# A change to a kernel

A Trainium2 kernel in raw Bass. Each change is traced through the code before it is run; then its result is given, and at the end why.

## The inputs

From the reference program:

~~~python
kernel_name = 'mk_macaron_d2_jaxref_r8_6435d7'
~~~

The reference program's inputs, by name, type and shape:

~~~text
L0_attn_x: float32 [8, 256, 128]
L0_attn_Wq: float32 [4, 128, 128]
L0_attn_bq: float32 [4, 128]
L0_attn_Wk: float32 [4, 128, 128]
L0_attn_bk: float32 [4, 128]
L0_attn_Wv: float32 [4, 128, 128]
L0_attn_bv: float32 [4, 128]
L0_attn_Wo: float32 [4, 128, 128]
L0_attn_bo: float32 [4, 128]
L0_attn_ln1_s: float32 [4, 128]
L0_attn_ln1_b: float32 [4, 128]
L0_attn_W1: float32 [4, 128, 512]
L0_attn_b1: float32 [4, 512]
L0_attn_W2: float32 [4, 512, 128]
L0_attn_b2: float32 [4, 128]
L0_attn_ln2_s: float32 [4, 128]
L0_attn_ln2_b: float32 [4, 128]
L0_ffn_router_w: float32 [8, 128]
L0_ffn_experts_bias: float32 [8]
L0_ffn_w1: float32 [8, 128, 256]
L0_ffn_w3: float32 [8, 128, 256]
L0_ffn_w2: float32 [8, 256, 128]
L0_ffn_sw1: float32 [1, 128, 256]
L0_ffn_sw3: float32 [1, 128, 256]
L0_ffn_sw2: float32 [1, 256, 128]
L1_attn_W_attn: float32 [128, 384]
L1_attn_b_attn: float32 [384]
L1_attn_W_proj: float32 [128, 128]
L1_attn_b_proj: float32 [128]
L1_ffn_gate_w: float32 [8, 128]
L1_ffn_w1: float32 [8, 128, 512]
L1_ffn_w2: float32 [8, 512, 128]
~~~

## The kernel

This version passes the check below. Parts that the changes do not touch are left out, as marked.

~~~python
from contextlib import ExitStack
import concourse.bass as bass
from concourse import mybir
F32 = mybir.dt.float32
# ... lines 5 to 10 stand in the diff
P = 128
SEQS, SEQ = 8, 256
TOK = SEQS * SEQ
TB = 512
NTB = TOK // TB
TILES = TOK // P
TPB = TB // P
SPB = TB // SEQ
EXP = 8
# ... lines 20 to 29 left out
EPS_OUT, EPS_IN, EPS_Z = 1e-5, 1e-6, 1e-6
NEG = -1e30
LAG0, RING0 = 4, 6
# ... lines 33 to 35 left out
ALL0 = NTB * UNITS0
# ... lines 37 to 45 left out
COL_RW = COL_BP + 1
COL_GW = COL_RW + EXP
NPAR = COL_GW + EXP
PARTS, ROW_MAX = 3, 24
SCALE = float(HD) ** -0.5
# ... lines 51 to 56 stand in the diff
              "sq2", "ln2", "exp2"]
# ... lines 58 to 71 left out
class Steps:
    def __init__(self, eng, sem):
        self.eng, self.sem, self.base, self.n = eng, sem, 0, 0
    def did(self, ins):
        self.n += 1
        ins.then_inc(self.sem, 1)
        return self.base + self.n
    def wait(self, mark=None):
        self.eng.wait_ge(self.sem, self.base + self.n if mark is None else mark)
# ... lines 81 to 90 left out
def f32(ap):
    return ap.bitcast(F32)
def macaron(nc, a, const, out):
    es = ExitStack()
    with es:
        def sem(name):
            return es.enter_context(nc.semaphore(name))
# ... lines 98 to 100 left out
        class Region:
            def __init__(self, at):
                self.at = at
            def __call__(self, name, shape, dt=F32):
                n = 2 if dt == BF16 else 4
                for s in shape[1:]:
                    n *= s
                t = nc.alloc_sbuf_tensor_at(name, shape, dt, offset=self.at)
                self.at += (n + 31) // 32 * 32
                assert self.at <= top + slab_bytes, (name, self.at - top)
                return t
        top = (top + 31) // 32 * 32
        sb = Region(top)
        xr = sb("xr", [P, TOK])
        z = sb("z", [P, TOK])
        yt_at = sb.at
        z_hi = sb("z_hi", [P, TOK], F32R)
        z_lo = sb("z_lo", [P, TOK], F32R)
        par = sb("par", [P, NPAR])
        ident = sb("ident", [P, P])
        centre = sb("centre", [P, P])
        mean_w = sb("mean_w", [P, P])
        ident_b = sb("ident_b", [P, P], BF16)
        bias_e = sb("bias_e", [P, EXP])
        iota_e = sb("iota_e", [P, EXP])
# ... lines 126 to 135 stand in the diff
        w0_raw = Region(sb.at)("w0_raw", [P, EXP + 1, W0])
        hid_at = sb.at
        hid = sb("hid", [P, FT, TB])
        wb = Region(sb.at)("wb", [P, NBLK, WB])
# ... lines 140 to 166 left out
        at = Region(h1.at)
# ... lines 168 to 204 left out
        aa = Region(h1_start)
# ... lines 206 to 209 left out
        wvp_lo = aa("wvp_lo", [P, 2, P], F32R)
        bst = aa("bst", [P, 2, HG])
        bstm = aa("bstm", [P, 2, HG])
        stk = [aa("stk0", [P, 2, HG, TB], F32R), Region(oht_at)("stk1", [P, 2, HG, TB], F32R)]
# ... lines 214 to 219 stand in the diff
        mneg = aa("mneg", [P, 2, 2, 2, HEADS])
        mT = aa("mT", [2 * HEADS, TB], F32R)
        ot = aa("ot", [P, HG, SEQ])
        orec = aa("orec", [P, 2, HEADS])
# ... lines 224 to 230 left out
        ps = es.enter_context(nc.psum_tensor("ps", [P, 8, TB], F32))
        OUT0 = (4, 5, 6, 7)
# ... lines 233 to 239 left out
        def last0(tb):
# ... lines 241 to 252 stand in the diff
            return t[:, tb * TB:(tb + 1) * TB] if isinstance(tb, int) else t[:, bass.ds(tb * TB, TB)]
# ... lines 254 to 268 left out
        ln_in = sem("ln_in")
        xc_ready, sq_ready = sem("xc_ready"), sem("sq_ready")
# ... lines 271 to 276 stand in the diff
        lg_ready, e21_ready, e21_in = sem("lg_ready"), sem("e21_ready"), sem("e21_in")
# ... lines 278 to 288 left out
        xt_ps, xtf_done, xth_done, xt_done = sem("xt_ps"), sem("xtf_done"), sem("xth_done"), sem("xt_done")
        sc_ready, sub_done, sce_done, prb_ready = sem("sc_ready"), sem("sub_done"), sem("sce_done"), sem("prb_ready")
# ... lines 291 to 297 left out
        wqkT_done, wst_done, cmask_done, vaug_ready = sem("wqkT_done"), sem("wst_done"), sem("cmask_done"), sem("vaug_ready")
# ... lines 299 to 403 left out
        def _(pe):
            def norm_parts(u0, src, busy=()):
                def xc(tb):
# ... lines 407 to 410 left out
                    pe.matmul(ps[:, BANK_XC + tb, :], centre[:], src(tb), start=True, stop=True).then_inc(xc_ready, 1)
                def var(tb):
                    pe.wait_ge(sq_ready, u0 + tb + 1)
                    if tb >= 2:
                        pe.wait_ge(log_done, u0 + tb - 1)
# ... lines 416 to 425 left out
                        var(tb)
# ... lines 427 to 432 stand in the diff
                    pe.wait_ge(z_ready, u0 + tb + 1)
                    for t in range(tb * TPB, (tb + 1) * TPB):
                        ins = pe.matmul(ps[:, LG_BANK, t * EXP:(t + 1) * EXP], z[:, t * P:(t + 1) * P],
                                        par[:, COL_RW:COL_RW + EXP], start=True, stop=True)
                    if tb == NTB - 1:
                        ins.then_inc(lg_ready, 1)
                def weights():
                    pe.wait_ge(cw_ready, call + 1)
                    pe.transpose(ps[:, CW_BANK, 0:P], cwc[:].rearrange("p e t -> p (e t)"), ident[:]).then_inc(cwT_ps, 1)
                def up(n):
                    tb, e, j = unit0(n)
                    if n >= 2:
                        pe.wait_ge(prod_done, U + n - 1)
                    if call == 0 and j == 0 and (e > 0 or n == 0) and tb == 0:
                        if e <= 4:
                            pe.wait_ge(w0_split, e + 1)
                        else:
                            pe.wait_ge(w0_low, e - 4)
                    for b, c in ((0, 0), (2, H0)):
                        w = slice(c + j * P, c + (j + 1) * P)
                        ins = mm3(pe, ps[:, b + n % 2, :], w0_hi[:, e, w], w0_lo[:, e, w], blk(z_hi, tb), blk(z_lo, tb))
                    ins.then_inc(gu_ready, 1)
                def down(n):
# ... lines 456 to 458 left out
                        pe.wait_ge(cwT_ready, call + 1)
# ... lines 460 to 467 stand in the diff
                    up(n)
                    if n >= LAG0:
                        down(n - LAG0)
                    if n == LAG0 + 1:
# ... lines 472 to 477 stand in the diff
                def centred(t, bank, n, b):
                    if b < 0:
                        pe.wait_ge(a0_in, t + 1)
                        src = blk(xr, t)
# ... lines 482 to 484 left out
                    pe.matmul(ps[:, bank, :], centre[:], src, start=True, stop=True).then_inc(a0_matmul[t], 1)
                def variance(t, bank, n, b):
                    pe.wait_ge(a0_scalar[t], S0(f"sq{n}", b))
                    pe.matmul(ps[:, bank, :], mean_w[:], ln_sq[:, t, :], start=True, stop=True).then_inc(a0_matmul[t], 1)
                def qkv(t, b, n):
                    w = wb[:, b, (1, 0, 2)[n] * P:(1, 0, 2)[n] * P + P]
                    pe.matmul(ps[:, (A0_K, A0_Q, A0_V)[n], :], w, blk(z, t), start=True, stop=True).then_inc(a0_matmul[t], 1)
# ... lines 492 to 494 left out
                def up(t, bank, b, k):
                    pe.wait_ge(a0_vector[t], V0("z1", b))
                    pe.matmul(ps[:, bank, :], wb[:, b, (4 + k) * P:(5 + k) * P], blk(z, t),
                              start=True, stop=True).then_inc(a0_matmul[t], 1)
# ... lines 499 to 503 left out
                for period in range(PERIODS):
# ... lines 505 to 543 left out
                    if rc:
                        centred(rc[0], A0_XC1, 1, rc[1])
# ... lines 546 to 553 stand in the diff
                    ins = pe.transpose(ps[:, X1[0], n * P:(n + 1) * P], wa_raw[:, n * P:(n + 1) * P], ident[:])
                ins.then_inc(wa_ps, 1)
            def attn1_weights():
                pe.wait_ge(wqkT_done, 1)
                for n, bank in enumerate((X1[1], Y1[0])):
                    pe.matmul(ps[:, bank, :], wqkT[:, n, :], rope[:, 0:HG * P], start=True, stop=True)
                    for hg in range(HG):
                        ins = pe.matmul(ps[:, Y1[1], n * HG + hg:n * HG + hg + 1], rope[:, hg * P:(hg + 1) * P],
                                        par[:, COL_BA + n:COL_BA + n + 1], start=True, stop=True)
                ins.then_inc(wa_ps, 1)
            def ffn1(call, ln):
# ... lines 565 to 576 stand in the diff
                pe.wait_ge(prb_ready, call + 1)
                for half in range(2):
                    ins = pe.transpose(ps[0:SEQS * EXP, PT1, half * P:(half + 1) * P],
                                       prb[:, half, :, :].rearrange("p n e -> p (n e)"), ident[:])
                ins.then_inc(pT_ready, 1)
                pe.wait_ge(top_ready, call + 1)
                for n, t in enumerate((gates, gidx_f)):
# ... lines 584 to 592 stand in the diff
                def gather(n):
                    pe.wait_ge(oh_done, n0 + n + 1)
                    pe.wait_ge(xt_done, NTB * call + n // SPB + 1)
                    if n < 2:
                        pe.wait_ge(xth_done, NTB * call + NTB)
# ... lines 598 to 604 left out
                def up(g):
                    half, e, p = unit1(g)
                    if e == 0 and p == 0:
                        pe.wait_ge(xg_done, n0 + (half + 1) * HALF1)
                    if half == 0 and p == 0:
                        pe.wait_ge(w1_lo_done, call * EXP + e + 1)
                    if g >= 2:
                        pe.wait_ge(gelu_done, G0 + g - 1)
                    x = slice(e * TB + half * SEQ, e * TB + (half + 1) * SEQ)
                    for f in range(2):
                        w = slice((2 * p + f) * P, (2 * p + f + 1) * P)
                        ins = mm3(pe, ps[:, H1[g % 2], f * SEQ:(f + 1) * SEQ], w1_hi[:, e, w], w1_lo[:, e, w], xg_hi[:, x], xg_lo[:, x])
                    ins.then_inc(h_ready, 1)
# ... lines 618 to 679 left out
                    down(g)
# ... lines 681 to 692 stand in the diff
                def project_in(tb, quad):
                    bank = 4 * quad
                    for k in range(4 * quad, 4 * quad + 4):
                        hg, n = divmod(k, 2)
                        w = slice(hg * P, (hg + 1) * P)
                        mm3(pe, ps[:, bank + k % 4, :], wst_hi[:, n, w], wst_lo[:, n, w], blk(z_hi, tb), blk(z_lo, tb)).then_inc(qk_ready, 1)
# ... lines 699 to 748 left out
                def values(tb):
                    mm3(pe, ps[:, 0, :], wvp_hi[:, 0, :], wvp_lo[:, 0, :], blk(z_hi, tb), blk(z_lo, tb)).then_inc(v_ready, 1)
# ... lines 751 to 755 left out
                def turn(tb):
                    pe.wait_ge(yo_done, SPB * (tb + 1))
                    for q in range(TPB):
                        ins = pe.transpose(ps[:, 2, q * P:(q + 1) * P], yo[:, tb % 2, q, :], ident[:])
                    ins.then_inc(turn_ready, 1)
# ... lines 761 to 771 stand in the diff
                        if s % SPB == 0:
                            pe.wait_ge(vaug_done, tb + 1)
                            if tb >= 2:
                                pe.wait_ge(ln_in, u0 + NTB + tb - 1)
# ... lines 776 to 796 left out
                    if s + 1 < SEQS:
                        pe.wait_ge(max_done, 3 * (s + 1) + 2)
# ... lines 799 to 804 stand in the diff
                        else:
# ... lines 806 to 825 left out
                    if s % SPB == 1:
# ... lines 827 to 834 left out
                        if tb + 1 < NTB:
# ... lines 836 to 843 stand in the diff
                for q in range(TPB):
                    ins = pe.transpose(ps[:, XT_BANKS[t], q * P:(q + 1) * P], x_tok[:, t * TPB + q, :], ident[:])
# ... lines 846 to 848 left out
            layer_norm(NTB * LN_FFN0, lambda tb: blk(xr, tb))
            pe.wait_ge(par_loaded, 16 * (len(PAR_NAMES) + 6))
            pe.transpose(ps[:, XT_BANKS[0], 0:NPAR], prow[:], ident[0:NPAR, 0:NPAR])
            pe.matmul(ps[:, XT_BANKS[0], P:P + EXP], ones_row[:], be_row[:], start=True, stop=True).then_inc(par_ready, 1)
# ... lines 853 to 864 stand in the diff
                for q in range(TPB):
                    ins = pe.transpose(ps[:, t, q * P:(q + 1) * P], xr[:, t * TB + q * P:t * TB + (q + 1) * P], ident[:])
                ins.then_inc(outT_ready, 1)
        @block.scalar
        def _(act):
            own = Steps(act, act_step)
            def norm_parts(u0, which, halves=True):
                def sq(tb):
                    act.wait_ge(xc_ready, u0 + tb + 1)
                    act.activation(ln_sq[:, tb, :], ps[:, BANK_XC + tb, :], ACT.Square).then_inc(sq_ready, 1)
                def log(tb):
                    act.wait_ge(var_ready, u0 + tb + 1)
                    act.activation(ln_rs[:, tb, :], ps[:, BANK_VAR + tb % 2, :], ACT.Ln, bias=eps[:, which:which + 1]).then_inc(log_done, 1)
                def exp(tb):
                    act.activation(ln_rs[:, tb, :], ln_rs[:, tb, :], ACT.Exp, scale=-0.5).then_inc(rs_ready, 1)
                def high(tb):
                    act.wait_ge(y_done, NTB * HALVED.index(u0 // NTB) + tb + 1)
                    act.copy(blk(z_hi, tb), blk(z, tb)).then_inc(zh_done, 1)
                def rest(made=0, loaded=False):
# ... lines 884 to 894 left out
                    act.wait_ge(log_done, u0 + NTB)
# ... lines 896 to 900 left out
                    if halves:
                        high(NTB - 1)
# ... lines 903 to 911 stand in the diff
                        act.wait_ge(prod_done, U + n - 1)
                    act.activation(fs[:, n % 2, :], ps[:, n % 2, :], ACT.Silu).then_inc(silu_done, 1)
                def high(n):
# ... lines 915 to 920 left out
                    act.copy(fh[:, n % RING0, :], fp[:, n % RING0, :]).then_inc(fhi_done, 1)
# ... lines 922 to 924 left out
                def weights():
                    act.wait_ge(cwT_ps, call + 1)
                    act.copy(cwT[:], ps[:, CW_BANK, 0:P]).then_inc(cwT_ready, 1)
                def split_high(e):
                    act.wait_ge(w0_loaded[2], 16 * W0_LOADS[2])
# ... lines 930 to 935 stand in the diff
                        high(n - 1)
                    if n == LAG0 + 1:
                        weights()
# ... lines 939 to 944 stand in the diff
                def square(t, bank, n, b):
                    act.wait_ge(a0_matmul[t], M0(f"xc{n}", b))
                    act.activation(ln_sq[:, t, :], ps[:, bank, :], ACT.Square).then_inc(a0_scalar[t], 1)
                def root(t, n, b):
                    act.wait_ge(a0_matmul[t], M0(f"var{n}", b))
                    which = 0 if b < 0 else 1
                    act.activation(ln_rs[:, t, :], ps[:, A0_VAR, :], ACT.Ln, bias=eps[:, which:which + 1]).then_inc(a0_scalar[t], 1)
                    act.wait_ge(a0_scalar[t], S0(f"ln{n}", b))
                    act.activation(ln_rs[:, t, :], ln_rs[:, t, :], ACT.Exp, scale=-0.5).then_inc(a0_scalar[t], 1)
# ... lines 954 to 979 left out
                for period in range(PERIODS):
# ... lines 981 to 1007 left out
                    if rc:
# ... lines 1009 to 1014 stand in the diff
                act.activation(sce[:], sce[:], ACT.Exp).then_inc(sce_done, 1)
                def turned(tb):
# ... lines 1017 to 1020 left out
                    act.copy(xtf[:, tb % 2, :], ps[:, XT1[tb], :]).then_inc(xtf_done, 1)
                    act.copy(xt_hi[:, tb * TPB:(tb + 1) * TPB, :], ps[:, XT1[tb], :].rearrange("p (q d) -> p q d", d=P)).then_inc(xth_done, 1)
                def split_high(e):
                    act.wait_ge(w1_loaded[e % (EXP // 2)], 16 * (2 * call + e // (EXP // 2) + 1))
                    act.copy(w1_hi[:, e, :], w1_raw[:, e % (EXP // 2), :]).then_inc(w1_hi_done, 1)
                def gathered(n):
# ... lines 1027 to 1029 left out
                    act.copy(xgf[:, n % 2, :], ps[:, Y1[n % 2], :]).then_inc(xgf_done, 1)
# ... lines 1031 to 1059 left out
                for g in range(2 * UNITS1):
# ... lines 1061 to 1067 left out
                    else:
                        if call == 0 and k == 3:
                            attn1_high()
                        if k in (5, 8, 11, 14):
# ... lines 1072 to 1079 stand in the diff
                        act.wait_ge(qk_ready, tb * 2 * HG + k + 1)
# ... lines 1081 to 1084 left out
                def maxima(s):
                    act.wait_ge(m_ready, s + 1)
                    act.copy(mT[:, s % SPB * SEQ:(s % SPB + 1) * SEQ], ps[0:2 * HEADS, 6, 0:SEQ]).then_inc(mT_done, 1)
# ... lines 1088 to 1092 left out
                def stacked(s):
                    act.wait_ge(o_ready, s + 1)
                    act.copy(ot[:].rearrange("p h t -> p (h t)"), ps[:, 4:6, :].rearrange("p g t -> p (g t)")).then_inc(ot_done, 1)
                def values(tb):
                    act.wait_ge(v_ready, tb + 1)
                    act.activation(vT[:], ps[:, 0, :], ACT.Identity, bias=par[:, COL_BA + 2:COL_BA + 3]).then_inc(vT_done, 1)
# ... lines 1099 to 1105 stand in the diff
                    if 0 <= s < SEQS:
# ... lines 1107 to 1117 left out
                    if s % SPB == 1:
                        if tb + 1 < NTB:
# ... lines 1120 to 1126 stand in the diff
                act.copy(xr[:, t * TB:(t + 1) * TB], ps[:, XT_BANKS[t], :]).then_inc(ln_in, 1)
            act.wait_ge(const_ready, 1)
# ... lines 1129 to 1140 stand in the diff
                act.copy(z[:, t * TB:(t + 1) * TB], ps[:, t, :]).then_inc(out_copied, 1)
        @block.vector
        def _(dve):
            own = Steps(dve, dve_step)
            def halves(hi, lo, src):
                own.did(dve.tensor_copy(hi, src))
                own.wait()
                return dve.tensor_tensor(lo, src, f32(hi), ALU.subtract)
            def layer_norm(u0):
                def normal(tb):
                    dve.wait_ge(rs_ready, u0 + tb + 1)
                    dve.tensor_tensor(blk(z, tb), ps[:, BANK_XC + tb, :], ln_rs[:, tb, :], ALU.mult).then_inc(y_done, 1)
                    dve.wait_ge(y_done, zh0 + tb + 1)
                def low(tb):
                    dve.wait_ge(zh_done, zh0 + tb + 1)
                    dve.tensor_tensor(blk(z_lo, tb), blk(z, tb), f32(blk(z_hi, tb)), ALU.subtract).then_inc(z_ready, 1)
                zh0 = NTB * HALVED.index(u0 // NTB)
                for tb in range(NTB):
                    normal(tb)
# ... lines 1160 to 1169 stand in the diff
                full = [P, TILES, EXP]
                def best():
# ... lines 1172 to 1174 left out
                    own.wait()
                    for t in range(TILES):
                        own.did(dve.max(mx[:, t, :], lg[:, t, :]))
                    own.wait()
                    dve.tensor_tensor(e21[:], mx[:, :, 0], mx[:, :, 1], ALU.subtract).then_inc(e21_in, 1)
# ... lines 1180 to 1182 left out
                def choose():
                    own.wait()
# ... lines 1185 to 1195 left out
                    own.wait()
                    dve.tensor_tensor(cwc[:].rearrange("p e t -> p t e"), oh1[:], oh2[:], ALU.add).then_inc(cw_ready, 1)
                def product(n):
# ... lines 1199 to 1202 left out
                    dve.tensor_tensor(f, fs[:, n % 2, :], ps[:, 2 + n % 2, :], ALU.mult).then_inc(prod_done, 1)
                def weigh(n):
# ... lines 1205 to 1208 left out
                    dve.tensor_tensor(f, f, cwb[:, x % CW_RING, :], ALU.mult).then_inc(weighed, 1)
                def add(tb):
                    dve.wait_ge(w2_done, U + last0(tb) + 1)
                    dve.scalar_tensor_tensor(out=blk(xr, tb), in0=ps[:, OUT0[tb], :], scalar=0.5, in1=blk(xr, tb),
                                             op0=ALU.mult, op1=ALU.add).then_inc(out_done, 1)
# ... lines 1214 to 1220 stand in the diff
                product(2)
# ... lines 1222 to 1224 left out
                for n in range(4, ALL0):
# ... lines 1226 to 1228 left out
                    if call == 0 and n in W0_EARLY:
                        split(1 + W0_EARLY.index(n))
# ... lines 1231 to 1236 stand in the diff
                def normal1(t, b):
                    dve.wait_ge(a0_scalar[t], S0("exp1", b))
                    dve.tensor_tensor(blk(z, t), ps[:, A0_XC1, :], ln_rs[:, t, :], ALU.mult).then_inc(a0_vector[t], 1)
                    dve.wait_ge(a0_vector[t], V0("y1", b))
                    dve.tensor_scalar(blk(z, t), blk(z, t), column("ln1_s", b), column("ln1_b", b),
                                      ALU.mult, ALU.add).then_inc(a0_vector[t], 1)
                def refine(t, b):
                    which = 0 if b < 0 else 1
                    dve.wait_ge(a0_square[t], b + 2)
                    dve.scalar_tensor_tensor(out=ln_sq[:, t, :], in0=ps[:, A0_VAR, :], scalar=eps[:, which:which + 1], in1=ln_sq[:, t, :],
                                             op0=ALU.add, op1=ALU.mult).then_inc(a0_vector[t], 1)
                def normal2(t, b):
                    dve.wait_ge(a0_vector[t], V0("m2", b))
                    dve.scalar_tensor_tensor(out=ln_rs[:, t, :], in0=ln_sq[:, t, :], scalar=-3.0, in1=ln_rs[:, t, :],
                                             op0=ALU.add, op1=ALU.mult).then_inc(a0_vector[t], 1)
# ... lines 1252 to 1330 left out
            def ffn1(call, ln):
# ... lines 1332 to 1334 left out
                scores = ps[:, SC1, 0:TILES * EXP].rearrange("p (t e) -> p t e", e=EXP)
# ... lines 1336 to 1413 left out
                def add(tb):
# ... lines 1415 to 1447 left out
                places(7)
# ... lines 1449 to 1455 stand in the diff
                    own.did(dve.reciprocal(orec[:], o[:, :, :, HD]))
                    own.wait()
                    q = s % SPB * 2
                    dve.tensor_tensor(yo[:, s // SPB % 2, q:q + 2, :].rearrange("p q (h d) -> p q h d", d=HD), o[:, :, :, 0:HD],
                                      orec[:, :, :, None].broadcast_to([P, 2, HEADS, HD]), ALU.mult).then_inc(yo_done, 1)
                def low(tb):
                    dve.wait_ge(yoh_done, tb + 1)
                    dve.tensor_tensor(yoT_lo[:], ps[:, 2, :], f32(yoT_hi[:]), ALU.subtract).then_inc(yol_done, 1)
                def add(tb):
                    dve.wait_ge(proj_ready, tb + 1)
                    dve.scalar_tensor_tensor(out=blk(xr, tb), in0=ps[:, OUT_BANK[tb], :], scalar=par[:, COL_BP:COL_BP + 1], in1=blk(xr, tb),
                                             op0=ALU.add, op1=ALU.add).then_inc(ln_in, 1)
                def stack(tb, quad):
                    for k in range(4 * quad, 4 * quad + 4):
                        hg, n = divmod(k, 2)
                        dve.wait_ge(hm_done, tb * (2 * HG) + k + 1)
                        dve.scalar_tensor_tensor(out=stk[tb % 2][:, n, hg, :], in0=ps[:, k, :], scalar=bst[:, n, hg:hg + 1],
                                                 in1=f32(hm[:, k % 2, :]), op0=ALU.add, op1=ALU.subtract).then_inc(stk_done, 1)
# ... lines 1474 to 1480 left out
                def maxima(s):
# ... lines 1482 to 1485 left out
                    own.wait()
                    own.did(dve.tensor_copy(mneg[:, s % 2, :, 0, :], hi))
                    own.wait()
                    dve.scalar_tensor_tensor(out=mneg[:, s % 2, :, 1, :], in0=src, scalar=-1.0, in1=hi, op0=ALU.mult,
                                             op1=ALU.subtract).then_inc(mneg_done, 1)
                def values(tb):
                    dve.wait_ge(vt_ready, tb + 1)
# ... lines 1493 to 1498 stand in the diff
                    if s + 1 < SEQS:
# ... lines 1500 to 1508 left out
                    if s % SPB == 1:
                        if tb + 1 < NTB:
                            values(tb + 1)
                        if tb >= 1:
                            low(tb - 1)
# ... lines 1514 to 1519 stand in the diff
            dve.wait_ge(w0_loaded[0], 16 * W0_LOADS[0])
            halves(w0_hi[:, 0, :], w0_lo[:, 0, :], w0_raw[:, 0, :]).then_inc(w0_split, 1)
            dve.wait_ge(const_ready, 2)
            own.did(dve.tensor_reduce(m8[:], m88[:].rearrange("r n e -> r e n"), AX.X, ALU.add))
            own.wait()
            dve.wait_ge(par_ready, 1)
            own.did(dve.tensor_copy(par[:], ps[:, XT_BANKS[0], 0:NPAR]))
            dve.tensor_copy(bias_e[:], ps[:, XT_BANKS[0], P:P + EXP]).then_inc(par_ready, 1)
            own.wait()
# ... lines 1529 to 1540 stand in the diff
            own = Steps(pool, pool_step)
            own.did(pool.memset(ident[:], 0.0))
            own.wait()
# ... lines 1544 to 1549 left out
            own.wait()
# ... lines 1551 to 1553 left out
            own.wait()
# ... lines 1555 to 1678 left out
~~~

## The check

Each version is built for the chip and then run in the instruction-level simulator with its race detector on. The run must end, and the outputs must be finite and agree with the reference within bounds. A version can fail by a data race, a semaphore race, a deadlock, NaN or inf, wrong values, a read of memory that it has not written, or a refusal by the build. The simulator fills memory that was never written with NaN and refuses most reads of bytes that still belong to an earlier tile.

## Change 1, to the kernel above

~~~diff
--- before.py
+++ after.py
@@ -5,6 +5,7 @@
 F32R = mybir.dt.float32r
 BF16 = mybir.dt.bfloat16
 U32 = mybir.dt.uint32
+I32 = mybir.dt.int32
 ALU = mybir.AluOpType
 ACT = mybir.ActivationFunctionType
 AX = mybir.AxisListType
@@ -51,6 +52,8 @@
 LN_FFN0, LN_FFN0B, LN_FFN1, LN_ATTN1, LN_FFN1B = range(5)
 HALVED = (LN_FFN0, LN_FFN0B, LN_ATTN1)
 BANK_XC, BANK_VAR = 4, 2
+ROOT_SEED = 1597463007.0
+ROOT_STEPS = 3
 LN, LN_EXP = "natural_log", "natural_log_exp_and_others"
 A0_MATMULS = ["k", "q", "v", "wo", "xc1", "var1", "up0", "up1", "up2", "up3", "down0", "down1", "down2", "down3", "xc2", "var2"]
 A0_SCALARS = ["exp_k", "exp_q", "ln_z", "exp_z", "gelu1", "gelu2", "sq1", "ln1", "exp1", "g0", "g1", "g2", "g3", "f",
@@ -126,10 +129,12 @@
         iota_p = sb("iota_p", [P, 2])
         iota_t = sb("iota_t", [P, SEQ])
         eps = sb("eps", [P, 3])
+        ln_v = sb("ln_v", [P, NTB, TPB])
+        ln_r = sb("ln_r", [P, NTB, TPB])
+        ln_t = sb("ln_t", [P, NTB, TPB])
         oht_at = sb.at
         ln_sq = sb("ln_sq", [P, NTB, TB])
         ln_rs = sb("ln_rs", [P, NTB, TB])
-        ln_y = ln_sq
         nsel = sb("nsel", [SEQS * EXP, SEQS, P], BF16)
         m8 = sb("m8", [SEQS * EXP, EXP])
         m88 = sb("m88", [SEQS * EXP, SEQS, EXP])
@@ -214,6 +219,7 @@
         hm = aa("hm", [P, 2, TB], F32R)
         vT = aa("vT", [P, TB])
         vaug = [aa("vaug0", [P, TPB, HEADS, 32]), Region(hid_at)("vaug1", [P, TPB, HEADS, 32])]
+        ln_sq_late = Region(aa.at)("ln_sq_late", [P, NTB, TB])
         ex = aa("ex", [P, SPB, 3, 4, TB])
         smax = aa("smax", [P, 2, 2, 4, HG])
         mneg_r = aa("mneg_r", [P, 2, 2, 4, HG], F32R)
@@ -241,12 +247,16 @@
             return SHARED0 + (tb + 1) * EXP * HT0 - 1
         LAST0 = [last0(tb) for tb in range(NTB)]
         H1, OUT1, X1, Y1 = (0, 1), (2, 3), (4, 5), (6, 7)
-        XT1, SC1, PT1, GI1 = (4, 5, 6, 7), 0, 1, 2
+        XT1, SC1, PT1, GI1 = (5, 6, 7, 0), 4, 1, 2
+        LN_BANK = {LN_FFN0B: (4, 5, 6, 7), LN_FFN1: OUT0, LN_ATTN1: (0, 1, 6, 7), LN_FFN1B: (0, 1, 3, 5)}
+        LN_SQ = {n: ln_sq_late if n == LN_ATTN1 else ln_sq for n in LN_BANK}
+        def later(n, tb):
+            return NTB * (n - LN_FFN0B) + tb + 1
         def unit1(g):
             half, k = divmod(g, UNITS1)
             return half, k // 2, k % 2
         XT_BANKS = (0, 1, 6, 7)
-        OUT_BANK = (3, 3, 3, 1)
+        OUT_BANK = (3, 3, 3, 7)
         A0_WO, A0_XC2, A0_VAR, A0_K, A0_Q, A0_V, A0_XC1 = range(7)
         A0_UP = (A0_XC1, 7, A0_K, A0_Q)
         def blk(t, tb):
@@ -271,6 +281,8 @@
         var_ready, rs_ready = sem("var_ready"), sem("rs_ready")
         y_done = sem("y_done")
         log_done = sem("log_done")
+        lxc_ready, lsq_ready, lxc_copied = sem("lxc_ready"), sem("lsq_ready"), sem("lxc_copied")
+        lvar_ready, root_ready, spread_ready = sem("lvar_ready"), sem("root_ready"), sem("spread_ready")
         zh_done = sem("zh_done")
         z_ready = sem("z_ready")
         w0_hi_ready, w0_split, w0_low = sem("w0_hi_ready"), sem("w0_split"), sem("w0_low")
@@ -427,6 +439,28 @@
                 return xc, rest
             def layer_norm(u0, src, busy=()):
                 norm_parts(u0, src, busy)[1]()
+            def ln_centre(n, tb):
+                pe.wait_ge(ln_in, NTB * n + tb + 1)
+                pe.matmul(ps[:, LN_BANK[n][tb], :], centre[:], blk(xr, tb), start=True, stop=True).then_inc(lxc_ready, 1)
+            def ln_variance(n, tb):
+                pe.wait_ge(lsq_ready, later(n, tb))
+                pe.wait_ge(lxc_copied, later(n, tb))
+                for q in range(TPB):
+                    ins = pe.matmul(ps[:, LN_BANK[n][tb], q:q + 1], LN_SQ[n][:, tb, q * P:(q + 1) * P], mean_w[:, 0:1], start=True, stop=True)
+                ins.then_inc(lvar_ready, 1)
+            def ln_spread(n, tb):
+                pe.wait_ge(root_ready, later(n, tb))
+                for q in range(TPB):
+                    ins = pe.matmul(ps[:, LN_BANK[n][tb], q * P:(q + 1) * P], ln_r[:, tb, q:q + 1].broadcast_to([P, P]), ident[:],
+                                    start=True, stop=True)
+                ins.then_inc(spread_ready, 1)
+            def scores(n, tb):
+                pe.wait_ge(z_ready, NTB * n + tb + 1)
+                for t in range(tb * TPB, (tb + 1) * TPB):
+                    ins = pe.matmul(ps[:, SC1, t * EXP:(t + 1) * EXP], z[:, t * P:(t + 1) * P],
+                                    par[:, COL_GW:COL_GW + EXP], start=True, stop=True)
+                if tb == NTB - 1:
+                    ins.then_inc(sc_ready, 1)
             def ffn0(call, ln):
                 u0, U = NTB * ln, call * ALL0
                 def logits(tb):
@@ -460,8 +494,17 @@
                     w = slice(2 * H0 + j * P, 2 * H0 + (j + 1) * P)
                     mm3(pe, ps[:, OUT0[tb], :], w0_hi[:, e, w], w0_lo[:, e, w], fh[:, n % RING0, :], fl[:, n % RING0, :],
                         start=(e == 0 and j == 0), stop=(e == EXP and j == HT0 - 1)).then_inc(w2_done, 1)
-                logits(0)
-                up(0)
+                if call == 1:
+                    for tb in range(NTB - 1):
+                        ln_spread(ln, tb)
+                    ln_variance(ln, NTB - 1)
+                    pe.wait_ge(z_ready, u0 + 1)
+                    up(0)
+                    ln_spread(ln, NTB - 1)
+                    logits(0)
+                else:
+                    logits(0)
+                    up(0)
                 for tb in range(1, NTB):
                     logits(tb)
                 for n in range(1, ALL0):
@@ -472,6 +515,19 @@
                         weights()
                 for n in range(ALL0 - LAG0, ALL0):
                     down(n)
+                    if call == 1 and n < ALL0 - 1:
+                        ln_centre(LN_FFN1, n - ALL0 + LAG0)
+                if call == 1:
+                    for tb in range(NTB - 1):
+                        ln_variance(LN_FFN1, tb)
+                    ln_centre(LN_FFN1, NTB - 1)
+                    for tb in range(NTB - 1):
+                        ln_spread(LN_FFN1, tb)
+                    ln_variance(LN_FFN1, NTB - 1)
+                    for tb in range(NTB - 1):
+                        scores(LN_FFN1, tb)
+                    ln_spread(LN_FFN1, NTB - 1)
+                    scores(LN_FFN1, NTB - 1)
             def attn0():
                 pe.wait_ge(wb_loaded, 16 * (5 + NBLK))
                 pe.wait_ge(a0_in, NTB)
@@ -546,8 +602,13 @@
                     if rd:
                         down(td, bd, 2)
                         down(td, bd, 3)
+                for tb in range(NTB - 1):
+                    ln_centre(LN_FFN0B, tb)
+                for tb in range(NTB - 1):
+                    ln_variance(LN_FFN0B, tb)
                 for t in range(NTB):
                     pe.wait_ge(a0_vector[t], V0("z2", NBLK - 1))
+                ln_centre(LN_FFN0B, NTB - 1)
             def attn1_turn():
                 pe.wait_ge(wa_loaded, 16 * 3)
                 for n in range(2):
@@ -565,12 +626,6 @@
                 u0 = NTB * ln
                 n0, G0, E0 = call * SEQS, call * 2 * UNITS1, call * 2 * EXP
                 for tb in range(NTB):
-                    pe.wait_ge(z_ready, u0 + tb + 1)
-                    for t in range(tb * TPB, (tb + 1) * TPB):
-                        ins = pe.matmul(ps[:, SC1, t * EXP:(t + 1) * EXP], z[:, t * P:(t + 1) * P],
-                                        par[:, COL_GW:COL_GW + EXP], start=True, stop=True)
-                ins.then_inc(sc_ready, 1)
-                for tb in range(NTB):
                     for q in range(TPB):
                         ins = pe.transpose(ps[:, XT1[tb], q * P:(q + 1) * P], z[:, tb * TB + q * P:tb * TB + (q + 1) * P], ident[:])
                     ins.then_inc(xt_ps, 1)
@@ -584,9 +639,9 @@
                     ins = pe.transpose(ps[:, GI1, n * 64:(n + 1) * 64], t[:].rearrange("r d k -> r (d k)"), ident[0:64, 0:64])
                 ins.then_inc(gi_ps, 1)
                 def indices(n):
-                    if n < 2:
-                        pe.wait_ge(xth_done, NTB * call + n + 1)
-                    else:
+                    if n == 1:
+                        pe.wait_ge(xth_done, NTB * call + 1)
+                    elif n >= 2:
                         pe.wait_ge(oh_done, n0 + n - 1)
                     pe.matmul(ps[:, X1[n % 2], :], nsel[:, n, :], blockd[:].rearrange("r e k -> r (e k)"),
                               start=True, stop=True).then_inc(ib_ready, 1)
@@ -681,12 +736,16 @@
                 scatter(HALF1 - 1)
                 for n in range(HALF1, SEQS):
                     outputs(n)
+                    if call == 0 and n == SEQS - 1:
+                        ln_centre(LN_ATTN1, 0)
+                        ln_centre(LN_ATTN1, 1)
                     if n > HALF1:
                         scatter(n - 1)
+                if call == 0:
+                    ln_centre(LN_ATTN1, 2)
                 scatter(SEQS - 1)
             def attn1():
                 u0 = NTB * LN_ATTN1
-                layer_norm(u0, lambda tb: blk(xr, tb))
                 def part(s, n, g, hg, lo, width):
                     t0 = s % SPB * SEQ + lo
                     return stk[s // SPB % 2][32 * g:32 * g + 32, n, hg, t0:t0 + width]
@@ -761,11 +820,19 @@
                 def project_out(tb):
                     pe.wait_ge(yol_done, tb + 1)
                     mm3(pe, ps[:, OUT_BANK[tb], :], wvp_hi[:, 1, :], wvp_lo[:, 1, :], yoT_hi[:], yoT_lo[:]).then_inc(proj_ready, 1)
-                pe.wait_ge(cmask_done, 1)
+                for tb in range(NTB - 1):
+                    ln_variance(LN_ATTN1, tb)
+                ln_centre(LN_ATTN1, NTB - 1)
+                for tb in range(NTB - 1):
+                    ln_spread(LN_ATTN1, tb)
+                ln_variance(LN_ATTN1, NTB - 1)
+                pe.wait_ge(y_done, NTB * HALVED.index(LN_ATTN1) + 2)
                 pe.wait_ge(z_ready, u0 + 1)
                 project_in(0, 0)
+                ln_spread(LN_ATTN1, NTB - 1)
                 pe.wait_ge(z_ready, u0 + NTB)
                 project_in(0, 1)
+                pe.wait_ge(cmask_done, 1)
                 for s in range(-1, SEQS + 1):
                     tb = s // SPB
                     if 0 <= s < SEQS:
@@ -799,6 +866,9 @@
                         plain(s + 1, 2)
                     if s >= 1:
                         outputs(s - 1, (2, 3)).then_inc(o_ready, 1)
+                    if s == SEQS:
+                        for t in range(NTB - 1):
+                            ln_centre(LN_FFN1B, t)
                     if 0 <= s < SEQS:
                         if s + 1 < SEQS:
                             pe.wait_ge(max_done, 3 * (s + 1) + 3)
@@ -836,8 +906,18 @@
                             values_turned(tb + 1)
                         if tb >= 1:
                             project_out(tb - 1)
+                for tb in range(NTB - 1):
+                    ln_variance(LN_FFN1B, tb)
                 turn(NTB - 1)
                 project_out(NTB - 1)
+                for tb in range(NTB - 1):
+                    ln_spread(LN_FFN1B, tb)
+                ln_centre(LN_FFN1B, NTB - 1)
+                ln_variance(LN_FFN1B, NTB - 1)
+                for tb in range(NTB - 1):
+                    scores(LN_FFN1B, tb)
+                ln_spread(LN_FFN1B, NTB - 1)
+                scores(LN_FFN1B, NTB - 1)
             pe.wait_ge(ident_ready, 1)
             for t in range(NTB):
                 pe.wait_ge(x_loaded[t], 16)
@@ -853,12 +933,9 @@
             pe.wait_ge(par_ready, 2)
             ffn0(0, LN_FFN0)
             attn0()
-            layer_norm(NTB * LN_FFN0B, lambda tb: blk(xr, tb))
             ffn0(1, LN_FFN0B)
-            layer_norm(NTB * LN_FFN1, lambda tb: blk(xr, tb))
             ffn1(0, LN_FFN1)
             attn1()
-            layer_norm(NTB * LN_FFN1B, lambda tb: blk(xr, tb))
             ffn1(1, LN_FFN1B)
             for t in range(NTB):
                 pe.wait_ge(ln_in, NTB * (LN_FFN1B + 1) + t + 1)
@@ -903,9 +980,23 @@
                 return sq, rest
             def layer_norm(u0, which, loaded=False, halves=True):
                 norm_parts(u0, which, halves)[1](0, loaded)
+            def ln_square(n, tb):
+                act.wait_ge(lxc_ready, later(n, tb))
+                act.activation(LN_SQ[n][:, tb, :], ps[:, LN_BANK[n][tb], :], ACT.Square).then_inc(lsq_ready, 1)
+            def ln_copy(n, tb):
+                act.wait_ge(lxc_ready, later(n, tb))
+                act.copy(blk(z, tb), ps[:, LN_BANK[n][tb], :]).then_inc(lxc_copied, 1)
+            def ln_high(n, tb):
+                act.wait_ge(y_done, NTB * HALVED.index(n) + tb + 1)
+                act.copy(blk(z_hi, tb), blk(z, tb)).then_inc(zh_done, 1)
             def ffn0(call, ln):
                 U, W = call * ALL0, call * (ALL0 - SHARED0)
                 act.preload_act_table_set("silu_and_others")
+                if call == 1:
+                    ln_square(ln, NTB - 1)
+                    ln_copy(ln, NTB - 1)
+                    for tb in range(NTB - 1):
+                        ln_high(ln, tb)
                 def gate(n):
                     act.wait_ge(gu_ready, U + n + 1)
                     if n >= 2:
@@ -930,6 +1021,8 @@
                     act.copy(w0_hi[:, e, :], w0_raw[:, e, :]).then_inc(w0_hi_ready, 1)
                 for n in range(ALL0):
                     gate(n)
+                    if call == 1 and n == 0:
+                        ln_high(ln, NTB - 1)
                     if n == 1:
                         weigh_two()
                     if n >= 1:
@@ -939,6 +1032,13 @@
                     if call == 0 and n in W0_LATE:
                         split_high(5 + W0_LATE.index(n))
                 high(ALL0 - 1)
+                if call == 1:
+                    for tb in range(NTB - 1):
+                        ln_square(LN_FFN1, tb)
+                        ln_copy(LN_FFN1, tb)
+                    ln_square(LN_FFN1, NTB - 1)
+                    ln_copy(LN_FFN1, NTB - 1)
+                    act.preload_act_table_set(LN_EXP)
             def attn0():
                 def column(name, b):
                     return par[:, COL[name] * NBLK + b:COL[name] * NBLK + b + 1]
@@ -1009,6 +1109,9 @@
                         square(rc[0], A0_XC1, 1, rc[1])
                     if rd:
                         fed(*rd)
+                for tb in range(NTB - 1):
+                    ln_square(LN_FFN0B, tb)
+                    ln_copy(LN_FFN0B, tb)
             def ffn1(call, ln):
                 n0, G0 = call * SEQS, call * 2 * UNITS1
                 act.wait_ge(sub_done, call + 1)
@@ -1072,8 +1175,11 @@
                             gated((k - 5) // 3)
                 for n in range(HALF1, SEQS):
                     gated(n)
+                if call == 0:
+                    for tb in range(NTB - 1):
+                        ln_square(LN_ATTN1, tb)
+                        ln_copy(LN_ATTN1, tb)
             def attn1():
-                layer_norm(NTB * LN_ATTN1, 0)
                 def stack(tb, quad):
                     for k in range(4 * quad, 4 * quad + 4):
                         hg, n = divmod(k, 2)
@@ -1099,7 +1205,14 @@
                 def turn(tb):
                     act.wait_ge(turn_ready, tb + 1)
                     act.copy(yoT_hi[:], ps[:, 2, :]).then_inc(yoh_done, 1)
+                ln_square(LN_ATTN1, 3)
+                ln_copy(LN_ATTN1, 3)
+                ln_high(LN_ATTN1, 0)
+                ln_high(LN_ATTN1, 1)
+                ln_high(LN_ATTN1, 2)
+                act.preload_act_table_set(LN_EXP)
                 stack(0, 0)
+                ln_high(LN_ATTN1, 3)
                 stack(0, 1)
                 for s in range(-1, SEQS + 1):
                     tb = s // SPB
@@ -1120,7 +1233,14 @@
                             values(tb + 1)
                         if tb >= 1:
                             turn(tb - 1)
+                for tb in range(NTB - 1):
+                    ln_square(LN_FFN1B, tb)
+                for tb in range(NTB - 2):
+                    ln_copy(LN_FFN1B, tb)
                 turn(NTB - 1)
+                ln_copy(LN_FFN1B, NTB - 2)
+                ln_square(LN_FFN1B, NTB - 1)
+                ln_copy(LN_FFN1B, NTB - 1)
             act.preload_act_table_set(LN)
             for t in range(NTB):
                 act.wait_ge(xT_ready, t + 1)
@@ -1129,12 +1249,9 @@
             layer_norm(NTB * LN_FFN0, 0, True)
             ffn0(0, LN_FFN0)
             attn0()
-            layer_norm(NTB * LN_FFN0B, 0)
             ffn0(1, LN_FFN0B)
-            layer_norm(NTB * LN_FFN1, 0, halves=False)
             ffn1(0, LN_FFN1)
             attn1()
-            layer_norm(NTB * LN_FFN1B, 0, halves=False)
             ffn1(1, LN_FFN1B)
             for t in range(NTB):
                 act.wait_ge(outT_ready, t + 1)
@@ -1160,10 +1277,31 @@
                     if tb >= 1:
                         low(tb - 1)
                 low(NTB - 1)
-            def layer_norm_whole(u0):
-                for tb in range(NTB):
-                    dve.wait_ge(rs_ready, u0 + tb + 1)
-                    dve.tensor_tensor(blk(z, tb), ps[:, BANK_XC + tb, :], ln_rs[:, tb, :], ALU.mult).then_inc(z_ready, 1)
+            def ln_root(n, first, last):
+                v, r, t = (x[:, first:last + 1, :] for x in (ln_v, ln_r, ln_t))
+                for tb in range(first, last + 1):
+                    dve.wait_ge(lvar_ready, later(n, tb))
+                    own.did(dve.tensor_scalar(ln_v[:, tb, :], ps[:, LN_BANK[n][tb], 0:TPB], EPS_OUT, None, ALU.add))
+                own.wait()
+                own.did(dve.tensor_scalar(r.bitcast(I32), v.bitcast(I32), -0.5, ROOT_SEED, ALU.mult, ALU.add))
+                own.wait()
+                for step in range(ROOT_STEPS):
+                    own.did(dve.tensor_tensor(t, r, r, ALU.mult))
+                    own.wait()
+                    own.did(dve.scalar_tensor_tensor(out=t, in0=t, scalar=-0.5, in1=v, op0=ALU.mult, op1=ALU.mult))
+                    own.wait()
+                    ins = dve.scalar_tensor_tensor(out=r, in0=t, scalar=1.5, in1=r, op0=ALU.add, op1=ALU.mult)
+                    if step < ROOT_STEPS - 1:
+                        own.did(ins)
+                        own.wait()
+                ins.then_inc(root_ready, last + 1 - first)
+            def ln_scale(n, tb):
+                done = y_done if n in HALVED else z_ready
+                dve.wait_ge(spread_ready, later(n, tb))
+                dve.tensor_tensor(blk(z, tb), ps[:, LN_BANK[n][tb], :], blk(z, tb), ALU.mult).then_inc(done, 1)
+            def ln_low(n, tb):
+                dve.wait_ge(zh_done, NTB * HALVED.index(n) + tb + 1)
+                dve.tensor_tensor(blk(z_lo, tb), blk(z, tb), f32(blk(z_hi, tb)), ALU.subtract).then_inc(z_ready, 1)
             def ffn0(call, ln):
                 U, W = call * ALL0, call * (ALL0 - SHARED0)
                 out_done = a0_in if call == 0 else ln_in
@@ -1214,7 +1352,19 @@
                 def split(e):
                     dve.wait_ge(w0_loaded[1], 16 * W0_LOADS[1])
                     halves(w0_hi[:, e, :], w0_lo[:, e, :], w0_raw[:, e, :]).then_inc(w0_split, 1)
+                if call == 1:
+                    ln_root(ln, 0, 2)
+                    ln_scale(ln, 0)
+                    ln_scale(ln, 1)
+                    ln_low(ln, 0)
+                    ln_scale(ln, 2)
+                    ln_root(ln, 3, 3)
+                    ln_low(ln, 1)
+                    ln_low(ln, 2)
+                    ln_scale(ln, 3)
                 product(0)
+                if call == 1:
+                    ln_low(ln, 3)
                 best()
                 product(1)
                 places(0, TILES // 2)
@@ -1231,6 +1381,11 @@
                     if n - LAG0 - 2 in LAST0:
                         add(LAST0.index(n - LAG0 - 2))
                 add(NTB - 1)
+                if call == 1:
+                    ln_root(LN_FFN1, 0, 2)
+                    ln_root(LN_FFN1, 3, 3)
+                    for tb in range(NTB):
+                        ln_scale(LN_FFN1, tb)
             def attn0():
                 def column(name, b):
                     return par[:, COL[name] * NBLK + b:COL[name] * NBLK + b + 1]
@@ -1449,7 +1604,14 @@
                 for tb in range(1, NTB):
                     add(tb)
             def attn1():
-                layer_norm(NTB * LN_ATTN1)
+                ln_root(LN_ATTN1, 0, 2)
+                ln_scale(LN_ATTN1, 0)
+                ln_scale(LN_ATTN1, 1)
+                ln_low(LN_ATTN1, 0)
+                ln_scale(LN_ATTN1, 2)
+                ln_root(LN_ATTN1, 3, 3)
+                ln_low(LN_ATTN1, 1)
+                ln_low(LN_ATTN1, 2)
                 def normalise(s):
                     dve.wait_ge(flip_ready, s + 1)
                     o = ps[:, 6:8, :].rearrange("p q (h d) -> p q h d", d=32)
@@ -1493,6 +1655,8 @@
                     dve.wait_ge(vaug_ready, 1)
                     dve.tensor_copy(vaug[tb % 2][:, :, :, 0:HD], ps[:, 1, :].rearrange("p (q h d) -> p q h d", h=HEADS, d=HD)).then_inc(vaug_done, 1)
                 stack(0, 0)
+                ln_scale(LN_ATTN1, 3)
+                ln_low(LN_ATTN1, 3)
                 stack(0, 1)
                 for s in range(-1, SEQS + 1):
                     tb = s // SPB
@@ -1514,6 +1678,12 @@
                             add(tb - 1)
                 low(NTB - 1)
                 add(NTB - 1)
+                ln_root(LN_FFN1B, 0, 2)
+                ln_scale(LN_FFN1B, 0)
+                ln_root(LN_FFN1B, 3, 3)
+                ln_scale(LN_FFN1B, 1)
+                ln_scale(LN_FFN1B, 2)
+                ln_scale(LN_FFN1B, 3)
             dve.wait_ge(ident_ready, 1)
             dve.tensor_scalar(centre[:], ident[:], -1.0 / P, None, ALU.add).then_inc(centre_ready, 1)
             own.did(dve.tensor_copy(ident_b[:], ident[:]))
@@ -1529,12 +1699,9 @@
             layer_norm(NTB * LN_FFN0)
             ffn0(0, LN_FFN0)
             attn0()
-            layer_norm(NTB * LN_FFN0B)
             ffn0(1, LN_FFN0B)
-            layer_norm_whole(NTB * LN_FFN1)
             ffn1(0, LN_FFN1)
             attn1()
-            layer_norm_whole(NTB * LN_FFN1B)
             ffn1(1, LN_FFN1B)
         @block.gpsimd
         def _(pool):
~~~

### Trace

1. The hunks in order.
- Constants: I32, ROOT_SEED and ROOT_STEPS are new.
- SBUF: ln_v, ln_r and ln_t are new, the alias ln_y goes, and ln_sq_late is placed at the offset of ex.
- PSUM: XT1 becomes (5,6,7,0), SC1 becomes 4, LN_BANK is new, and OUT_BANK[3] moves from 1 to 7.
- Semaphores: lxc_ready, lsq_ready, lxc_copied, lvar_ready, root_ready and spread_ready are new.
- PE: ln_centre, ln_variance, ln_spread and scores are added and placed into ffn0, attn0, ffn1 and attn1. The later layer_norm calls go, the scores block leaves ffn1, and the `indices` waits change.
- ACT: ln_square, ln_copy and ln_high are placed in the same phases.
- DVE: ln_root, ln_scale and ln_low replace the later norms.

2. New operands. `r.bitcast(I32)` from `v.bitcast(I32)` with -0.5 and ROOT_SEED is the integer reciprocal-root guess, computed in fp32. The Trainium skill says integer operands are converted and exact only below 2^24. Bits near 1.06e9 times -0.5 plus 1.597e9 give a positive number near 1.07e9, off by tens of units. Three Newton steps, r*(1.5 - 0.5*v*r*r), absorb that. The DVE scale takes one PSUM input and one SBUF input, which is legal. ln_v, ln_r and ln_t are written before their first reads, and `own.wait()` separates the stages.

3. Numbering. `later(n, tb)` = 4*(n-1)+tb+1: FFN0B 1..4, FFN1 5..8, ATTN1 9..12, FFN1B 13..16. ln_in for norm n is waited at 4n+tb+1. The final wait, 4*5+t+1, agrees with this.

4. FFN0B. PE centres and takes variances for tb 0..2 in attn0, then centres tb 3. ACT squares and copies 0..2 in attn0, then 3 at the start of ffn0(1), so lxc_copied reaches 4. Could the split order stall? PE spread 0..2 needs root_ready 1..3, which `ln_root(ln, 0, 2)` gives from lvar_ready 1..3. PE variance 3 needs lsq_ready 4 and lxc_copied 4, and ACT gives both before its first ln_high. DVE ln_low(0) needs zh_done 5, from ln_high(0), which needs y_done 5, from ln_scale(0). ln_root(3,3) then gets lvar_ready 4. PE's `up(0)` precedes spread 3 but needs only tile 0. No loop of waits forms.

5. FFN1. Centres 0..2 are queued between the last downs and wait for ln_in 9..11. The DVE adds for those blocks come in its unit loop and need only w2_done of earlier units, so they do not need the last downs. ACT posts lsq and lxc_copied 5..7, then 8. PE variances 0..2, centre 3, spreads 0..2, variance 3 match DVE's roots (0..2), root 3, scales 0..3. Does `scores` on bank 4 hit DVE's read of bank 4 in ln_scale(0)? The wait `z_ready, NTB*n+tb+1` is 9 for tile 0, and that scale posts it, so the bank is free.

6. ATTN1. ACT's `for tb in range(NTB - 1)` at the end of ffn1(0) does both square and copy, so lxc_copied becomes 11, and `ln_copy(LN_ATTN1, 3)` makes 12. PE variances 0..2 need at most 11. project_in(0,0) writes banks 0..3, while tiles 0 and 1 of the norm sit in banks 0 and 1. `pe.wait_ge(y_done, 4*2+2)` is 10, so both have been read. Spread 3 uses bank 7 and project_in(0,1) follows z_ready 16. The overlap of ln_sq_late with ffn1 buffers depends on lines left out (206-209, 140-204).

7. FFN1B, PE side. At s = 8, `ln_centre(LN_FFN1B, t)` runs for t = 0..2 on banks 0, 1, 3 and waits for ln_in 17..19. project_out(2) ran at s = 7, and DVE add(2) in the same trip gives 19 after reading bank 3. lxc_ready then reaches 15. After the loop the PE order is:
`for tb in range(NTB - 1): ln_variance(LN_FFN1B, tb)` and then `turn(NTB - 1)`.
ln_variance waits for both `lsq_ready` and `lxc_copied` at later(4, tb): 13, 14, 15.

8. FFN1B, ACT side. After its loop:
`for tb in range(NTB - 1): ln_square(...)` brings lsq_ready to 15.
`for tb in range(NTB - 2): ln_copy(...)` covers tb 0 and 1 only, so lxc_copied goes 12 to 14.
`turn(NTB - 1)` starts with `act.wait_ge(turn_ready, 4)`.
`ln_copy(LN_FFN1B, NTB - 2)`, the fifteenth increment, stands after that turn.

9. Could turn_ready already be 4? PE `turn` posts one per call. ACT calls turn(tb-1) at s = 3, 5, 7, for 0, 1, 2; s = -1 has tb = -1 and s = 8 is even. PE project_out(tb-1) follows the same trips and the only printed call for block 3 is the one after the loop. The PE lines 827-834 that call turn inside the loop are left out, but block 3 cannot be turned at s = 7: `yo_done >= SPB*4` = 8 needs normalise(7), whose inputs come from outputs(7), issued at s = 8. The explicit `turn(NTB - 1)` after the loop posts the fourth.

10. Could lxc_copied have an extra increment? The semaphore is new and only ln_copy posts it. Its calls are 3+1, 3+1, 3+1, then 2 before the turn: 14. PE variance 2 needs 15. The engines take their queues in order, so PE cannot reach `turn(3)` past its wait, and ACT cannot reach the third copy past its own.

11. Neighbours. DVE does low(3), waiting for yoh_done 4 from ACT turn(3), so it is stuck behind both and offers no way out. The OUT_BANK[3] move to bank 7 comes after yo_done 8 and so after normalise(7) has read banks 6 and 7; this part is sound.

12. Weighing. PE waits for lxc_copied 15 while ACT waits for turn_ready 4, and each increment lies behind the other's wait. This holds on every schedule. A region overlap of ln_sq_late in hidden lines would come earlier, but nothing printed shows one. The forecast is a hang at the end of attn1.

Verdict before the run: it deadlocks (chance of passing: 3 in 100).

### Result

The version deadlocked.

~~~text
DeadlockException: Deadlock detected!
simulate(): machine quiescent with 63 timeline(s) still parked — deadlock:
  core 0 I-10686: parked on SemWait { wait: SyncWait { sync_type: semaphore, id: 181, ant_name: Some("xtf_done"), wait_mode: sem_ge_imm, wait_value: Some(5), wait_reg: None }, receive_overhead_ns: 8 }
  core 0 I-435: parked on SemWait { wait: SyncWait { sync_type: semaphore, id: 179, ant_name: Some("w1_lo_done"), wait_mode: sem_ge_imm, wait_value: Some(9), wait_reg: None }, receive_overhead_ns: 0 }
  core 0 I-4714: parked on SemWait { wait: SyncWait { sync_type: semaphore, id: 143, ant_name: Some("lxc_copied"), wait_mode: sem_ge_imm, wait_value: Some(15), wait_reg: None }, receive_overhead_ns: 29 }
[cut]
~~~

## Trying a fix

Steps 7 to 12 found it: `lxc_copied` at 15 is PE's `ln_variance(LN_FFN1B, 2)`, and the cut list omits ACT's `turn_ready` 4. With PE's order kept, the fifteenth copy must precede ACT's `turn(NTB - 1)`. Moving it on ACT keeps PE's order; no other printed phase splits its copies around a turn.

~~~diff
--- before.py
+++ after.py
@@ -1236,8 +1236,7 @@
                 for tb in range(NTB - 1):
                     ln_square(LN_FFN1B, tb)
-                for tb in range(NTB - 2):
+                for tb in range(NTB - 1):
                     ln_copy(LN_FFN1B, tb)
                 turn(NTB - 1)
-                ln_copy(LN_FFN1B, NTB - 2)
                 ln_square(LN_FFN1B, NTB - 1)
                 ln_copy(LN_FFN1B, NTB - 1)
~~~

Copies 13 to 15 need only `lxc_ready` 15, already posted at s = 8, so PE's variances pass and its fourth turn releases ACT. The total stays 16. The earlier copy writes tile 2 of `z`, whose attention readers finished before those centres. The main risk is a second fault in the second `ffn1`, which has not run with the new banks, or a left-out buffer laid over `z`; both look unlikely. Chance of passing: 87 in 100.

The patched version passed the check.

The run confirms that all of `ln_copy` 13 to 15 can precede ACT's `turn(NTB - 1)`, and that the second `ffn1` then runs to the end within bounds; it was not run on a chip. The patch cures the fault. It gives up only the late place of the tile 2 copy, so ACT's last turn now follows that copy. PE's `turn(NTB - 1)` ahead of `ln_variance(LN_FFN1B, 2)` was another place to mend.

## Why change 1 failed

Each engine issues in order, so a wait is satisfiable only if the increment that it needs is not queued behind a wait for something that the waiting engine has yet to issue. The code decides this case. Before the change, `layer_norm(NTB * LN_FFN1B, ...)` followed `attn1()` on PE and on ACT, so the last turn was complete on both before the norm began. A chip would hang too; the Trainium skill's page on debugging hangs lists an unsatisfiable set of semaphore waits as a cause.

The trace in hindsight. The forecast was right. Steps 7 to 10 decided it, and they hold. Step 6 left open the overlap of `ln_sq_late` with buffers in left-out lines. The patched version keeps that placement and passed with the race detector on, so the run showed no fault from it. Step 9 noted that some PE lines that call `turn` are left out; the deadlock supports its conclusion that block 3 is not turned inside the loop.

To carry over. When a norm's steps are interleaved by hand with another stage on several in-order engines, count each new semaphore up to every wait and compare the order of the two engines' calls around a shared hand-off such as `turn`. For every wait, whether it guards a read or an overwrite, check whether the increment it needs is queued behind a wait for something that the waiting engine has yet to issue.
